# A change to a kernel

A Trainium2 kernel in raw Bass. Each change is traced through the code before it is run; then its result is given, and at the end why.

## The inputs

From the reference program:

~~~python
kernel_name = 'mk_xattn_ffn_d2_seqx_r8_8733a9'
~~~

The reference program's inputs, by name, type and shape:

~~~text
x: float32 [8, 128, 128]
ctx_1024: float32 [8, 128, 128]
L0_xattn_wqg: float32 [128]
L0_xattn_bqg: float32 [128]
L0_xattn_wkg: float32 [128]
L0_xattn_bkg: float32 [128]
L0_xattn_wvg: float32 [128]
L0_xattn_bvg: float32 [128]
L0_xattn_wql: float32 [128]
L0_xattn_bql: float32 [128]
L0_xattn_wkl: float32 [128]
L0_xattn_bkl: float32 [128]
L0_xattn_wvl: float32 [128]
L0_xattn_bvl: float32 [128]
L0_xattn_wp: float32 [128]
L0_xattn_bp: float32 [128]
L0_ffn_sim_matrix: float32 [128, 16]
L0_ffn_gates: float32 [16]
L0_ffn_q_proj: float32 [16, 128, 64]
L0_ffn_k_proj: float32 [16, 128, 64]
L0_ffn_v_proj: float32 [16, 128, 64]
L0_ffn_o_proj: float32 [16, 64, 128]
L1_xattn_Wk: float32 [128, 128]
L1_xattn_bk: float32 [128]
L1_xattn_Wq: float32 [128, 128]
L1_xattn_bq: float32 [128]
L1_xattn_Wc: float32 [128, 128]
L1_xattn_bc: float32 [128]
L1_ffn_Wg: float32 [128, 8]
L1_ffn_W1: float32 [8, 128, 176]
L1_ffn_W2: float32 [8, 128, 176]
L1_ffn_W3: float32 [8, 176, 128]
L1_ffn_Ws1: float32 [128, 352]
L1_ffn_Ws2: float32 [128, 352]
L1_ffn_Ws3: float32 [352, 128]
~~~

## The kernel

This version passes the check below. Parts that the changes do not touch are left out, as marked.

~~~python
import math
from contextlib import ExitStack
import concourse.bass as bass
from concourse import mybir
F32 = mybir.dt.float32
F32R = mybir.dt.float32r
BF16 = mybir.dt.bfloat16
I32 = mybir.dt.int32
ALU = mybir.AluOpType
ACT = mybir.ActivationFunctionType
AX = mybir.AxisListType
NB = 8
T = 128
C = 128
H0, D0 = 4, 32
E0, HD = 16, 64
H1, D1 = 16, 8
E1, HID = 8, 176
HS = 2 * HID
HALF = NB // 2
EPS = 1e-5
NEG = -1e30
RUP = HS + E1 * HID
NSHARED = HS // 128
NROUTED = E1 * HID // 128
NCH = NSHARED + NROUTED + 1
S0_SCALE = C ** -0.5
A_SCALE = HD ** -0.5
S1_SCALE = D1 ** -0.5
Q3 = 4 * NB + 3
NU = 2 * NB
F4 = Q3 + 23
LAST = F4 + 2 * NCH + 4
ON_POOL = 2 * NCH - 2
WQG, BQG, WQL, BQL, WVG, BVG, WVL, BVL, WP = range(9)
R_BP, R_BC, R_BK, R_BQ = range(4)
def bc(ap, axis, n):
    a = ap.unsqueeze(axis)
    shape = list(a.shape)
    shape[axis] = n
    return a.to_broadcast(shape)
def build(nc, x_d, ctx_d, ctxT_d, cols_d, rows_d, kv_d, wattn_d, wqkv_d, wo_d, wa_d, wb_d, wdn_d, wg_d, out_d):
    starts, ends = {}, {}
    with ExitStack() as ctx:
        def sb(name, shape, dt=F32):
            t = ctx.enter_context(nc.sbuf_tensor(name, shape, dt))
            ends[name] = nc.sbuf_base
            starts[name] = nc.sbuf_base - math.prod(shape[1:]) * mybir.dt.size(dt)
            return t
        def over(name, shape, dt, under, skip=0):
            at = starts[under] + skip
            assert at + math.prod(shape[1:]) * mybir.dt.size(dt) <= ends[under]
            return nc.alloc_sbuf_tensor_at(name, shape, dt, offset=at)
        def sem(name):
            return ctx.enter_context(nc.semaphore(name))
# ... lines 56 to 79 left out
        part8 = sb("part8", [128, E1])
        part4 = sb("part4", [128, 4])
        sel4 = sb("sel4", [128, 4, 128], F32R)
        sel = sb("sel", [128, E0, 128], BF16)
        sel2 = sb("sel2", [128, E0 // 2, 2, HD], BF16)
        selw = sb("selw", [128, E1, HID], BF16)
        st = sb("st", [128, 4, NB, 6])
        mv = sb("mv", [128, 4, NB, 2])
        ve = sb("ve", [128, 4, NB])
        rstd = sb("rstd", [128, 4, NB])
        hn = sb("hn", [128, NB])
        rhn = sb("rhn", [128, NB])
        xna = sb("xna", [T, NB, C])
        xnb = sb("xnb", [T, NB, C])
        xn2T = sb("xn2T", [C, NB, T])
        xn4T = xn2T[:, :, :].rearrange("p b t -> p (b t)")
        kw = sb("kw", [C, 2, 2, HALF, D0])
        kb = sb("kb", [C, 2, D0])
        cm = sb("cm", [C, 2, 2 * HALF])
        cs = sb("cs", [C, 2, 2 * HALF])
        sim2 = sb("sim2", [C, E0])
        simn = sb("simn", [C, E0])
        sgate = sb("sgate", [128, E0])
        lg = sb("lg", [T, NB, E0])
        ga = sb("ga", [T, NB, E0])
        f1 = sb("f1", [T, NB, E0])
        f2 = sb("f2", [T, NB, E0])
        gv = sb("gv", [T, 6, NB])
        gin = sb("gin", [T, NB, E0])
        gex = sb("gex", [T, NB, E0])
        rw = sb("rw", [T, NB, E0])
        parts = sb("parts", [T, NB, 128], BF16)
        rwT = sb("rwT", [128, NB, T], BF16)
        wparts = sb("wparts", [T, NB, 128], BF16)
        wT = sb("wT", [128, NB * T], BF16)
        hm = sb("hm", [C, 2, E0, T])
        qk = sb("qk", [T, 2, 2 * HD])
        v2 = sb("v2", [T, 2, 2, HD])
        qkT = sb("qkT", [HD, 2, 2, T])
        s2 = sb("s2", [T, 2, T])
        mx2 = sb("mx2", [T, NB])
        nmx2 = sb("nmx2", [T, NB])
        den2 = sb("den2", [T, NB])
        rden2 = sb("rden2", [T, NB])
        pn = sb("pn", [T, 2, T])
        pT2 = sb("pT2", [T, 2, T])
        aT = sb("aT", [2 * HD, 2, T])
        m16 = sb("m16", [128, E0])
        mixT = sb("mixT", [2 * HD, E0 // 2, T])
        qf = sb("qf", [T, C])
        qsp = sb("qsp", [T, 16, 4, D1])
        ks = sb("ks", [128, NB, 4, T], F32R)
        qs = sb("qs", [128, NB, 4, T], F32R)
        xn3T = sb("xn3T", [C, T])
        vm = sb("vm", [T, 2, H1, 32])
        ksp = sb("ksp", [T, NB * H1, 4, D1])
        exT = sb("exT", [T, 2, 4, 4 * T])
        negm = sb("negm", [T, 2, 4, 4])
        msp = sb("msp", [T, 4, 32])
        mT = sb("mT", [128, 2, T], F32R)
        ysb = sb("ysb", [128, 4, T])
        ry = sb("ry", [T, H1])
        yq = sb("yq", [T, H1, D1])
        yT = sb("yT", [C, 2, T])
        vT = exT[:, 0, :, :].rearrange("p a n -> p (a n)").rearrange("p (v n) -> p v n", v=2)
        bd = exT[:, 1, :, :].rearrange("p a n -> p (a n)").rearrange("p (f v i n) -> p f v i n", f=2, v=2, i=HALF)
        early = hm[:, 1, :, :].rearrange("p e t -> p (e t)")
        sc = early[:, 0:512].rearrange("p (f v i e) -> p f v i e", f=2, v=2, i=HALF)
        sc2 = early[:, 512:1024].rearrange("p (f v i e) -> p f v i e", f=2, v=2, i=HALF)
        ff = hm[:, :, :, :].rearrange("p a e t -> p (a e t)").rearrange("p (k n) -> p k n", n=4 * T)
        gated, hid = ff[:, 0:2, :], ff[:, 2:4, :]
        outT = xna[:, :, :].rearrange("p b c -> p (b c)").rearrange("p (h n) -> p h n", h=2)
        x4hi = over("x4hi", [C, NB * T], F32R, "wqkv")
        x4lo = over("x4lo", [C, NB * T], F32R, "wqkv", 4 * NB * T)
        walo = over("walo", [C, RUP], F32R, "wa")
        wblo = over("wblo", [C, RUP], F32R, "wb")
        wdlo = over("wdlo", [128, NCH, C], F32R, "wdn")
        wparts_up = ks[:, :, :, :].rearrange("p b g t -> p (b g t)")
        wahi, wbhi = wparts_up[:, 0:RUP], wparts_up[:, RUP:2 * RUP]
        wdhi = over("wdhi", [128, NCH, C], F32R, "ksp")
        hparts = qs[:, :, :, :].rearrange("p b g t -> p (b g t)").rearrange("p (k n) -> p k n", n=4 * T)
        hhi, hlo = hparts[:, 0:3, :], hparts[:, 3:6, :]
        psum = ctx.enter_context(nc.psum_tensor("psum", [128, 8, 512], F32))
        PB = [psum[:, i, :] for i in (0, 4, 1, 5, 2, 6, 7, 3)]
        score_pair, turned_pair = psum[:, 0:2, :], psum[:, 2:4, :]
        ld_x = [sem(f"ld_x{i}") for i in range(2)]
        ld_ctx = [sem(f"ld_ctx{i}") for i in range(2)]
        ld_vec = sem("ld_vec")
        ld_ctxT = sem("ld_ctxT")
        ld_attn = sem("ld_attn")
        ld_qkv = sem("ld_qkv")
        ld_o = sem("ld_o")
        ld_up = sem("ld_up")
        ld_dn = sem("ld_dn")
        c_id = sem("c_id"); c_ones = sem("c_ones"); c_pool = sem("c_pool"); pool_step = sem("pool_step")
        c_part = sem("c_part"); c_sel = sem("c_sel")
        zeroed = sem("zeroed")
        dve_step = sem("dve_step")
        ve_ready = sem("ve_ready"); rstd_ready = sem("rstd_ready")
        hn_ready = sem("hn_ready"); rhn_ready = sem("rhn_ready")
        k1_used = sem("k1_used"); s_used = sem("s_used"); x1_ready = sem("x1_ready"); lg_used = sem("lg_used")
        x2_ready = sem("x2_ready"); klo_ready = sem("klo_ready"); khi_ready = sem("khi_ready"); x3_ready = sem("x3_ready"); xbc_ready = sem("xbc_ready")
        nmx_ready = sem("nmx_ready"); mixw_ready = sem("mixw_ready")
        k1_ready = sem("k1_ready"); sim2_ready = sem("sim2_ready"); simsum_ready = sem("simsum_ready")
        ssq_ready = sem("ssq_ready"); simr_ready = sem("simr_ready"); simn_ready = sem("simn_ready")
        egate_ready = sem("egate_ready"); vT_ready = sem("vT_ready")
        xn1_ready = sem("xn1_ready"); s_ready = sem("s_ready"); sc_ready = sem("sc_ready"); sce_ready = sem("sce_ready")
        bd_ready = sem("bd_ready"); att_ready = sem("att_ready")
        xn2_ready = sem("xn2_ready"); xn2T_ps = sem("xn2T_ps"); xn2T_ready = sem("xn2T_ready")
        lg_ps = sem("lg_ps"); gin_ready = sem("gin_ready"); gex_ready = sem("gex_ready")
        parts_ready = sem("parts_ready"); rwT_ps = sem("rwT_ps"); rwT_ready = sem("rwT_ready")
        rb_ready = sem("rb_ready"); hm_ready = sem("hm_ready"); qkv_done = sem("qkv_done")
        qk_ready = sem("qk_ready"); qkT_ps = sem("qkT_ps"); qkT_ready = sem("qkT_ready")
        s2_ps = sem("s2_ps"); s2_ready = sem("s2_ready"); p2_ready = sem("p2_ready"); pn_ready = sem("pn_ready")
        pT2_ps = sem("pT2_ps"); pT2_ready = sem("pT2_ready"); aT_ps = sem("aT_ps"); aT_ready = sem("aT_ready")
        mix_ready = sem("mix_ready"); o_ready = sem("o_ready")
        kp_ready = sem("kp_ready"); ksp_ready = sem("ksp_ready"); ksT_ps = sem("ksT_ps"); ks_ready = sem("ks_ready")
        xn3_ready = sem("xn3_ready"); xn3T_ps = sem("xn3T_ps"); xn3T_ready = sem("xn3T_ready")
        qp_ready = sem("qp_ready"); qsp_ready = sem("qsp_ready"); qsT_ps = sem("qsT_ps"); qs_ready = sem("qs_ready")
        vm_ready = sem("vm_ready")
        s3_ready = sem("s3_ready"); mx3_ready = sem("mx3_ready"); msp_ready = sem("msp_ready")
        mT_ps = sem("mT_ps"); mT_ready = sem("mT_ready"); sT_ready = sem("sT_ready"); ex_ready = sem("ex_ready")
        pv_done = sem("pv_done"); y_ready = sem("y_ready"); z_ps = sem("z_ps"); z_used = sem("z_used"); yT_ps = sem("yT_ps")
        yT_ready = sem("yT_ready"); c_ready = sem("c_ready")
        xn4_ready = sem("xn4_ready"); xn4T_ps = sem("xn4T_ps"); xn4T_ready = sem("xn4T_ready")
        rt_ps = sem("rt_ps"); rt_used = sem("rt_used"); rin_ready = sem("rin_ready"); rex_ready = sem("rex_ready")
        wparts_ready = sem("wparts_ready"); wT_ps = sem("wT_ps"); wT_ready = sem("wT_ready")
        up_ready = sem("up_ready"); gated_ready = sem("gated_ready"); prod_ready = sem("prod_ready")
        hid_ready = sem("hid_ready"); hhi_ready = sem("hhi_ready"); hlo_ready = sem("hlo_ready")
        x4hi_ready = sem("x4hi_ready"); x4lo_ready = sem("x4lo_ready")
        whi_ready = sem("whi_ready"); wlo_ready = sem("wlo_ready"); wdlo_ready = sem("wdlo_ready"); down_done = sem("down_done")
        out_ready = sem("out_ready"); stored = sem("stored")
        def bs(hf):
            return slice(HALF * hf, HALF * hf + HALF)
        def head_rows(h):
            return slice(D0 * h, D0 * h + D0)
        def chunk_rows(ch):
            return min(128, RUP - 128 * ch)
        def is_routed(k):
            return NSHARED <= k % NCH < NSHARED + NROUTED
        def n_routed(k):
            return NROUTED * (k // NCH) + min(max(k % NCH + 1 - NSHARED, 0), NROUTED)
        def routed_chunk(r):
            return (r - 1) // NROUTED * NCH + NSHARED + (r - 1) % NROUTED
        def tail(hf):
            return Q3 + 2 * (HALF * hf + HALF - 1) + 10
        def quarter(j):
            return slice(32 * j, 32 * j + 32)
        def score_bank(j):
            return 2 * (j % 2)
        def turned_score_bank(j):
            return 4 + 3 * (j % 2)
        def key_bank(hf):
            return 0 if hf else 5
        def turned_key_bank(b):
            return (6, 7, 7, 3, 7, 3, 7, 3)[b]
        def keys_of(hf):
            return slice(HALF * H1 * hf, HALF * H1 * hf + HALF * H1)
        def query_bank(b):
            return 7 if b < HALF else 6
        def router_bank(hf):
            return 5 if hf else 6
        def weights_in(hf):
            return tail(hf) + 9
        def b_read(eng, k):
            if is_routed(k):
                eng.wait_ge(prod_ready, n_routed(k))
            else:
                eng.wait_ge(hid_ready, k + 1)
# ... lines 249 to 273 left out
            def link(ins):
                steps[0] += 1
                ins.then_inc(pool_step, 1)
                pool.wait_ge(pool_step, steps[0])
# ... lines 278 to 282 left out
            def power(dst, src, signal):
                nc.gpsimd.tensor_tensor(dst, src, m16[:, 0:src.shape[1]], ALU.pow).then_inc(signal, 1)
            def rstd_of(n, k, b0, b1):
                pool.wait_ge(ve_ready, n)
                power(rstd[:, k, b0:b1], ve[:, k, b0:b1], rstd_ready)
# ... lines 288 to 305 left out
            def fill_vm(b):
                if b >= 2:
                    pool.wait_ge(pv_done, b - 1)
                nc.gpsimd.tensor_copy(vm[:, b % 2, :, 0:D1], cx[:, b, :].rearrange("p (h i) -> p h i", i=D1)).then_inc(vm_ready, 1)
            def add_bc(b):
                pool.wait_ge(xn3_ready, b + 1)
                nc.gpsimd.tensor_tensor(xr[:, b, :], xr[:, b, :], rows[:, R_BC, :], ALU.add).then_inc(xbc_ready, 1)
# ... lines 313 to 319 left out
            def low_part(dst, src, hi):
                return nc.gpsimd.tensor_tensor(dst, src, hi.bitcast(F32), ALU.subtract)
            def split_x4(hf):
                cols4 = slice(512 * hf, 512 * hf + 512)
                pool.wait_ge(x4hi_ready, hf + 1)
                low_part(x4lo[:, cols4], xn4T[:, cols4], x4hi[:, cols4]).then_inc(x4lo_ready, 1)
            def split_up(ch):
                c = slice(128 * ch, 128 * ch + chunk_rows(ch))
                pool.wait_ge(whi_ready, ch + 1)
                low_part(walo[:, c], wa[:, c], wahi[:, c])
                low_part(wblo[:, c], wb[:, c], wbhi[:, c]).then_inc(wlo_ready, 1)
            def split_hidden(k):
                n = chunk_rows(k % NCH)
                pool.wait_ge(hhi_ready, k + 1)
                if k >= 3:
                    pool.wait_ge(down_done, k - 2)
                low_part(hlo[0:n, k % 3, :], hid[0:n, k % 2, :], hhi[0:n, k % 3, :]).then_inc(hlo_ready, 1)
            for s in range(Q3, LAST):
                for b in range(NB):
                    if s == Q3 + 2 * b + 8:
                        rstd_of(5 + NB + b, 3, b, b + 1)
                    if b >= 2 and s == Q3 + 2 * b + 2:
                        fill_vm(b)
                for hf in range(2):
                    if s == tail(hf):
                        split_x4(hf)
                if 0 <= s - F4 + 3 < NCH:
                    split_up(s - F4 + 3)
                if 0 <= s - F4 - 1 < ON_POOL:
                    split_hidden(s - F4 - 1)
        @block.scalar
        def _(act):
            act.dma_start(colsim[:, :], cols_d).then_inc(ld_vec, 16)
            for h in range(H0):
                act.dma_start(kv[head_rows(h), :, :].rearrange("p v e -> p (v e)"), kv_d[h, :].partition_broadcast(D0)).then_inc(ld_vec, 16)
            act.wait_ge(ld_vec, 16 * 6)
            nc.scalar.activation(sgate[:, :], gates[:, :], ACT.Exp, scale=-1.0).then_inc(egate_ready, 1)
            def scaled_values(v, w, b):
                act.wait_ge(ld_ctxT, 16)
                nc.scalar.activation(vT[:, v, :], cxT[:, :], ACT.Identity, bias=cols[:, b:b + 1],
                                     scale=cols[:, w:w + 1]).then_inc(vT_ready, 1)
            def exp_channels(hf):
                act.wait_ge(sc_ready, hf + 1)
                nc.scalar.activation(sc2[:, hf, :, :, :], sc[:, hf, :, :, :], ACT.Exp, scale=S0_SCALE).then_inc(sce_ready, 1)
            def take_xn2T(hf):
                act.wait_ge(xn2T_ps, hf + 1)
                nc.scalar.activation(xn2T[:, bs(hf), :].rearrange("p b t -> p (b t)"), PB[6 + hf][:, :], ACT.Copy).then_inc(xn2T_ready, 1)
            def gate_exp(hf):
                act.wait_ge(gin_ready, hf + 1)
                nc.scalar.activation(gex[:, 0:HALF, :], gin[:, 0:HALF, :], ACT.Exp).then_inc(gex_ready, 1)
            def take_rwT(hf):
                act.wait_ge(rwT_ps, hf + 1)
                nc.scalar.activation(rwT[:, bs(hf), :].rearrange("p b t -> p (b t)"), PB[7 if hf else 2][:, 0:256].bitcast(BF16), ACT.Copy).then_inc(rwT_ready, 1)
            def high_keys(hf):
                act.wait_ge(kp_ready, hf + 1)
                nc.scalar.activation(ksp[:, keys_of(hf), 0:4:2, :].bitcast(F32R), bc(PB[key_bank(hf)][:, :].rearrange("p (h d) -> p h d", d=D1), 2, 2),
                                     ACT.Copy).then_inc(khi_ready, 1)
            def repeat_low_keys(hf):
                act.wait_ge(klo_ready, hf + 1)
                nc.scalar.activation(ksp[:, keys_of(hf), 3, :], ksp[:, keys_of(hf), 1, :], ACT.Copy).then_inc(ksp_ready, 1)
            def take_ks(b):
                act.wait_ge(ksT_ps, b + 1)
                nc.scalar.activation(ks[:, b, :, :].rearrange("p g t -> p (g t)"), PB[turned_key_bank(b)][:, :], ACT.Copy).then_inc(ks_ready, 1)
            scaled_values(0, WVG, BVG)
            exp_channels(0)
            scaled_values(1, WVL, BVL)
            high_keys(0)
            high_keys(1)
            act.wait_ge(c_part, 1)
            nc.scalar.activation(identb[:, :], ident[:, :], ACT.Copy)
            nc.scalar.activation(sel[:, :, :], bc(part16[:, :], 2, 128), ACT.Copy).then_inc(c_sel, 1)
            repeat_low_keys(0)
            take_ks(0)
            take_ks(1)
            take_xn2T(0)
            exp_channels(1)
            repeat_low_keys(1)
            for b in range(2, NB):
                take_ks(b)
            gate_exp(0)
            take_rwT(0)
            def wide_marks():
                nc.scalar.activation(sel2[:, :, :, :].rearrange("p r j d -> p (r j) d"), bc(part16[:, :], 2, HD), ACT.Copy)
                nc.scalar.activation(selw[:, :, :], bc(part8[:, :], 2, HID), ACT.Copy).then_inc(c_sel, 1)
                nc.scalar.activation(sel4[:, :, :], bc(part4[:, :], 2, 128), ACT.Copy).then_inc(c_sel, 1)
            def take_qkv(b):
                act.wait_ge(qkv_done, 4 * b + 4)
                if b >= 2:
                    act.wait_ge(aT_ps, b - 1)
                bank = PB[0 if b % 2 == 0 else 2]
                nc.scalar.activation(qk[:, b % 2, :], bank[:, 0:2 * HD], ACT.Copy)
                nc.scalar.activation(v2[:, b % 2, :, :], bc(bank[:, 2 * HD:3 * HD], 1, 2), ACT.Copy).then_inc(qk_ready, 1)
            def take_qkT(b):
                act.wait_ge(qkT_ps, b + 1)
                if b >= 2:
                    act.wait_ge(s2_ps, b - 1)
                nc.scalar.activation(qkT[:, b % 2, :, :].rearrange("p a t -> p (a t)"), PB[1][0:HD, 0:2 * T], ACT.Copy).then_inc(qkT_ready, 1)
            def exp2(b):
                act.wait_ge(s2_ready, b + 1)
                act.wait_ge(nmx_ready, b + 1)
                if b >= 2:
                    act.wait_ge(pT2_ps, b - 1)
                nc.scalar.activation(pn[:, b % 2, :], s2[:, b % 2, :], ACT.Exp, bias=nmx2[:, b:b + 1], scale=A_SCALE,
                                     accum_out=den2[:, b:b + 1]).then_inc(p2_ready, 1)
            def take_pT(b):
                act.wait_ge(pT2_ps, b + 1)
                if b >= 2:
                    act.wait_ge(aT_ps, b - 1)
                nc.scalar.activation(pT2[:, b % 2, :], PB[3][:, 0:T], ACT.Copy).then_inc(pT2_ready, 1)
            def take_aT(b):
                act.wait_ge(aT_ps, b + 1)
                if b >= 2:
                    act.wait_ge(mix_ready, 2 * (b - 1))
                nc.scalar.activation(aT[:, b % 2, :], PB[3][:, 0:T], ACT.Copy).then_inc(aT_ready, 1)
            def take_xn3T(b):
                act.wait_ge(xn3T_ps, b + 1)
                if b >= 1:
                    act.wait_ge(qp_ready, b)
                nc.scalar.activation(xn3T[:, :], PB[query_bank(b)][:, 0:T], ACT.Copy).then_inc(xn3T_ready, 1)
            def take_qs(b):
                act.wait_ge(qsT_ps, b + 1)
                nc.scalar.activation(qs[:, b, :, :].rearrange("p g t -> p (g t)"), PB[query_bank(b)][:, :], ACT.Copy).then_inc(qs_ready, 1)
            def exp3(h):
                b, p = h // 2, h % 2
                act.wait_ge(sT_ready, h + 1)
                if b >= 2:
                    act.wait_ge(pv_done, b - 1)
                nc.scalar.activation(exT[:, b % 2, 2 * p:2 * p + 2, :], turned_pair, ACT.Exp).then_inc(ex_ready, 1)
            def take_mT(b):
                act.wait_ge(mT_ps, b + 1)
                if b >= 2:
                    act.wait_ge(sT_ready, 2 * (b - 1))
                nc.scalar.activation(mT[:, b % 2, :], PB[1][:, 0:T], ACT.Copy).then_inc(mT_ready, 1)
            def take_y(b):
                act.wait_ge(pv_done, b + 1)
                if b >= 1:
                    act.wait_ge(z_ps, b)
                nc.scalar.activation(ysb[:, :, :].rearrange("p g t -> p (g t)"), PB[3][:, :], ACT.Copy).then_inc(y_ready, 1)
            def take_yT(b):
                act.wait_ge(yT_ps, b + 1)
                if b >= 2:
                    act.wait_ge(c_ready, b - 1)
                nc.scalar.activation(yT[:, b % 2, :], PB[5][:, 0:T], ACT.Copy).then_inc(yT_ready, 1)
            def take_xn4T(hf):
                act.wait_ge(xn4T_ps, hf + 1)
                nc.scalar.activation(xn4T[:, 512 * hf:512 * hf + 512], PB[router_bank(hf)][:, :], ACT.Copy).then_inc(xn4T_ready, 1)
                act.wait_ge(xn4T_ready, hf + 1)
                nc.scalar.activation(x4hi[:, 512 * hf:512 * hf + 512], xn4T[:, 512 * hf:512 * hf + 512], ACT.Copy).then_inc(x4hi_ready, 1)
            def high_weights(ch):
                n = chunk_rows(ch)
                c = slice(128 * ch, 128 * ch + n)
                if ch == 0:
                    act.wait_ge(ld_up, 48)
                    act.wait_ge(ld_dn, 32)
                    act.wait_ge(ksT_ps, NB)
                    act.wait_ge(sT_ready, NU)
                nc.scalar.activation(wahi[:, c], wa[:, c], ACT.Copy)
                nc.scalar.activation(wbhi[:, c], wb[:, c], ACT.Copy)
                nc.scalar.activation(wdhi[0:n, ch, :], wdn[0:n, ch, :], ACT.Copy).then_inc(whi_ready, 1)
            def high_hidden(k):
                n = chunk_rows(k % NCH)
                act.wait_ge(hid_ready, k + 1)
                if k >= 3:
                    act.wait_ge(down_done, k - 2)
                nc.scalar.activation(hhi[0:n, k % 3, :], hid[0:n, k % 2, :], ACT.Copy).then_inc(hhi_ready, 1)
            def router_exp(hf):
                act.wait_ge(rin_ready, hf + 1)
                nc.scalar.activation(gex[:, 0:HALF, 0:E1], gin[:, 0:HALF, 0:E1], ACT.Exp).then_inc(rex_ready, 1)
            def take_wT(hf):
                act.wait_ge(wT_ps, hf + 1)
                nc.scalar.activation(wT[:, 512 * hf:512 * hf + 512], PB[router_bank(hf)][:, 0:256].bitcast(BF16), ACT.Copy).then_inc(wT_ready, 1)
            def silu(k):
                act.wait_ge(up_ready, k + 1)
                if k >= 2:
                    b_read(act, k - 2)
                n = chunk_rows(k % NCH)
                nc.scalar.activation(gated[0:n, k % 2, :], PB[0 if k % 2 == 0 else 2][0:n, :], ACT.Silu).then_inc(gated_ready, 1)
            def result(hf):
                act.wait_ge(down_done, NCH * (hf + 1))
                nc.scalar.activation(outT[:, hf, :], PB[5 if hf else 6][:, :], ACT.Copy).then_inc(out_ready, 1)
            for s in range(LAST):
                if s - F4 in (NCH + 3, 2 * NCH + 3):
                    result(0 if s - F4 == NCH + 3 else 1)
                if s == 1:
                    wide_marks()
                if s == 4:
                    take_xn2T(1)
                if s == 13:
                    take_rwT(1)
                for b in reversed(range(NB)):
                    if s == 4 * b + 4:
                        take_qkv(b)
                    if s == 4 * b + 5:
                        take_qkT(b)
                    if s == 4 * b + 7:
                        exp2(b)
                    if s == 4 * b + 9:
                        take_pT(b)
                    if s == 4 * b + 10:
                        take_aT(b)
                    if s == 4 * b + 16:
                        take_xn3T(b)
                    if s == 4 * b + 19:
                        take_qs(b)
                if s == 10:
                    gate_exp(1)
                if 0 <= s - Q3 - 3 < NU:
                    exp3(s - Q3 - 3)
                for b in range(NB):
                    if s == Q3 + 2 * b + 5:
                        take_y(b)
                    if s == Q3 + 2 * b + 7:
                        take_yT(b)
                    if s == Q3 + 2 * b + 2:
                        take_mT(b)
                for hf in range(2):
                    if s == tail(hf):
                        take_xn4T(hf)
                    if s == tail(hf) + 5:
                        router_exp(hf)
                    if s == weights_in(hf):
                        take_wT(hf)
                if 0 <= s - F4 + 3 < NCH:
                    high_weights(s - F4 + 3)
                if 0 <= s - F4 < 2 * NCH:
                    silu(s - F4)
                if 0 <= s - F4 - 1 < 2 * NCH:
                    high_hidden(s - F4 - 1)
        @block.vector
        def _(dve):
            steps = [0]
            def link(ins):
                steps[0] += 1
                ins.then_inc(dve_step, 1)
                dve.wait_ge(dve_step, steps[0])
            V = nc.vector
            def stats(k, b0, b1):
                for b in range(b0, b1):
                    ins = V.bn_stats(st[:, k, b, :], xr[:, b, :])
                link(ins)
                for b in range(b0, b1):
                    ins = V.bn_aggr(mv[:, k, b, :], st[:, k, b, :])
                link(ins)
                V.tensor_scalar(ve[:, k, b0:b1], mv[:, k, b0:b1, 1], EPS, None, ALU.add).then_inc(ve_ready, 1)
            def normalise(dst, k, b0, b1, n, signal):
                dve.wait_ge(rstd_ready, n)
                for b in range(b0, b1):
                    ins = V.tensor_scalar(dst[:, b, :], xr[:, b, :], mv[:, k, b, 0:1], rstd[:, k, b:b + 1],
                                          ALU.subtract, ALU.mult)
                ins.then_inc(signal, 1)
            def greatest(l, vi, e, n):
                link(V.tensor_reduce(gv[:, vi, 0:n], l, AX.X, ALU.max))
                link(V.tensor_tensor(ga[:, 0:n, 0:e], l, bc(gv[:, vi, 0:n], 2, e), ALU.is_equal))
            def earliest(f, vi, e, n):
                link(V.tensor_tensor(ga[:, 0:n, 0:e], ga[:, 0:n, 0:e], bc(order[:, E0 - e:E0], 1, n), ALU.mult))
                link(V.tensor_reduce(gv[:, vi, 0:n], ga[:, 0:n, 0:e], AX.X, ALU.max))
                link(V.tensor_tensor(f, ga[:, 0:n, 0:e], bc(gv[:, vi, 0:n], 2, e), ALU.is_equal))
# ... lines 577 to 616 left out
            def sim_norm():
                dve.wait_ge(simsum_ready, 1)
                V.tensor_scalar(sim2[:, :], PB[7][:, 0:E0], 1e-24, None, ALU.max).then_inc(ssq_ready, 1)
            def gate_levels():
                dve.wait_ge(egate_ready, 1)
                link(V.tensor_scalar(sgate[:, :], sgate[:, :], 1.0, None, ALU.add))
                V.reciprocal(sgate[:, :], sgate[:, :])
# ... lines 624 to 657 left out
            def low_keys(hf):
                dve.wait_ge(khi_ready, hf + 1)
                V.tensor_tensor(ksp[:, keys_of(hf), 1, :], PB[key_bank(hf)][:, :].rearrange("p (h d) -> p h d", d=D1),
                                ksp[:, keys_of(hf), 0, :], ALU.subtract).then_inc(klo_ready, 1)
            def channel_softmax(hf):
                w = sc[:, hf, :, :, :].rearrange("p v i e -> p (v i) e")
                e = sc2[:, hf, :, :, :].rearrange("p v i e -> p (v i) e")
                dve.wait_ge(zeroed, 1)
                dve.wait_ge(sce_ready, hf + 1)
                link(V.tensor_reduce(cs[:, hf, :], e, AX.X, ALU.add))
                link(V.reciprocal(cs[:, hf, :], cs[:, hf, :]))
                link(V.scalar_tensor_tensor(out=w, in0=e, scalar=wp2[:, 0:1], in1=bc(cs[:, hf, :], 2, D0), op0=ALU.mult, op1=ALU.mult))
            def turn_heads(hf):
                w = sc[:, hf, :, :, :].rearrange("p v i e -> p (v i) e")
                for h in range(H0):
                    r = head_rows(h)
                    ins = V.transpose(bd[r, hf, :, :, r].rearrange("p v i e -> p (v i) e"), w[r, :, :])
                ins.then_inc(bd_ready, 1)
            def after_channels(hf):
                dve.wait_ge(att_ready, hf + 1)
                x = xr[:, bs(hf), :].rearrange("p b c -> p (b c)")
                V.tensor_tensor(x, x, PB[4 + hf][:, :], ALU.add).then_inc(x1_ready, 1)
                dve.wait_ge(x1_ready, hf + 1)
                stats(1, HALF * hf, HALF * hf + HALF)
            def norms(hf):
                n = hn[:, bs(hf)]
                link(V.tensor_tensor(n, rstd[:, 1, bs(hf)], rstd[:, 1, bs(hf)], ALU.mult))
                link(V.scalar_tensor_tensor(out=n, in0=n, scalar=float(C), in1=mv[:, 1, bs(hf), 1], op0=ALU.mult, op1=ALU.mult))
                V.tensor_scalar(n, n, 1e-24, None, ALU.max).then_inc(hn_ready, 1)
            def gate(hf, step):
                l, g0, mark = lg[:, 0:HALF, :], gv[:, 0, 0:HALF], f1[:, 0:HALF, :]
                if step == 0:
                    dve.wait_ge(lg_ps, hf + 1)
                    dve.wait_ge(rhn_ready, hf + 1)
                    V.tensor_tensor(l, PB[5 if hf else 1][:, 0:HALF * E0].rearrange("p (b e) -> p b e", e=E0),
                                    bc(rhn[:, bs(hf)], 2, E0), ALU.mult).then_inc(lg_used, 1)
                    dve.wait_ge(lg_used, hf + 1)
                    link(V.tensor_tensor(l, l, bc(sgate[:, :], 1, HALF), ALU.subtract))
                two_best(E0, HALF, step)
                if step == 4:
                    link(V.tensor_scalar(gv[:, 1, 0:HALF], g0, 0.0, None, ALU.is_le))
                    link(V.tensor_tensor(mark, mark, bc(gv[:, 1, 0:HALF], 2, E0), ALU.mult))
                    link(V.scalar_tensor_tensor(out=f2[:, 0:HALF, :], in0=l, scalar=0.0, in1=mark, op0=ALU.is_gt, op1=ALU.max))
                    link(V.tensor_scalar(g0, g0, 0.0, None, ALU.max))
                    V.scalar_tensor_tensor(out=gin[:, 0:HALF, :], in0=l, scalar=0.0, in1=bc(g0, 2, E0),
                                           op0=ALU.max, op1=ALU.subtract).then_inc(gin_ready, 1)
                if step == 5:
                    dve.wait_ge(gex_ready, hf + 1)
                    weigh(E0, HALF, f2[:, 0:HALF, :])
                if step == 6:
                    dve.wait_ge(zeroed, 2)
                    three_parts(E0, HALF, parts, HALF * hf).then_inc(parts_ready, 1)
# ... lines 710 to 738 left out
            for step in range(7):
                gate(0, step)
            def scale_hidden(i):
                b, q = i // 4, i % 4
                dve.wait_ge(rb_ready, i + 1)
                if i >= 8:
                    dve.wait_ge(qkv_done, i - 7)
                V.tensor_tensor(hm[:, b % 2, 4 * q:4 * q + 4, :], bc(xn2T[:, b, :], 1, 4),
                                PB[4 if i % 2 == 0 else 6][:, :].rearrange("p (e t) -> p e t", e=4), ALU.mult).then_inc(hm_ready, 1)
            def split(src, dst, hi, lo):
                s4 = bc(src[:, :].rearrange("p (h d) -> p h d", d=D1), 2, 2)
                link(V.tensor_copy(dst[:, :, hi, :].bitcast(F32R), s4))
                return V.tensor_tensor(dst[:, :, lo, :], s4, dst[:, :, hi, :], ALU.subtract)
# ... lines 752 to 764 left out
            def softmax2_norm(b):
                dve.wait_ge(p2_ready, b + 1)
                link(V.reciprocal(rden2[:, b:b + 1], den2[:, b:b + 1]))
                V.tensor_scalar(pn[:, b % 2, :], pn[:, b % 2, :], rden2[:, b:b + 1], None, ALU.mult).then_inc(pn_ready, 1)
            def mix(b, i):
                dve.wait_ge(mixw_ready, 2 * b + i + 1)
                dve.wait_ge(aT_ready, b + 1)
                if b >= 1:
                    dve.wait_ge(o_ready, b)
                V.tensor_tensor(mixT[:, 4 * i:4 * i + 4, :], bc(aT[:, b % 2, :], 1, 4),
                                PB[5][:, :].rearrange("p (r t) -> p r t", r=4), ALU.mult).then_inc(mix_ready, 1)
            def after_mixture(b):
# ... lines 777 to 780 left out
            def softmax3(h):
                b, p = h // 2, h % 2
                dve.wait_ge(s3_ready, h + 1)
                if b >= 2:
                    dve.wait_ge(msp_ready, b - 1)
                V.tensor_reduce(negm[:, b % 2, 2 * p:2 * p + 2, :], score_pair.rearrange("p j (g k) -> p j g k", g=4),
                                AX.X, ALU.max, negate=True).then_inc(mx3_ready, 1)
# ... lines 788 to 802 left out
            def after_attention(b):
                dve.wait_ge(c_ready, b + 1)
                dve.wait_ge(xbc_ready, b + 1)
                V.tensor_tensor(xr[:, b, :], xr[:, b, :], PB[5][:, 0:C], ALU.add).then_inc(x3_ready, 1)
                dve.wait_ge(x3_ready, b + 1)
                stats(3, b, b + 1)
            def route(hf, step):
                if step == 0:
                    dve.wait_ge(rt_ps, hf + 1)
                    V.tensor_copy(lg[:, 0:HALF, 0:E1], PB[router_bank(hf)][:, 0:HALF * E1].rearrange("p (b e) -> p b e", e=E1)).then_inc(rt_used, 1)
                    dve.wait_ge(rt_used, hf + 1)
                two_best(E1, HALF, step)
                if step == 3:
                    V.tensor_tensor(gin[:, 0:HALF, 0:E1], lg[:, 0:HALF, 0:E1], bc(gv[:, 0, 0:HALF], 2, E1), ALU.subtract).then_inc(rin_ready, 1)
            def route_weights(hf, step):
                if step == 0:
                    dve.wait_ge(rex_ready, hf + 1)
                    weigh(E1, HALF, f1[:, 0:HALF, 0:E1])
                if step == 1:
                    dve.wait_ge(zeroed, 3)
                    three_parts(E1, HALF, wparts, HALF * hf).then_inc(wparts_ready, 1)
            def hidden(k):
                ch = k % NCH
                n = chunk_rows(ch)
                bank = PB[7 if k % 2 == 0 else 1][0:n, :]
                dve.wait_ge(gated_ready, k + 1)
                if k >= 2:
                    dve.wait_ge(hlo_ready, k - 1)
                if not is_routed(k):
                    V.tensor_tensor(hid[0:n, k % 2, :], gated[0:n, k % 2, :], bank, ALU.mult).then_inc(hid_ready, 1)
                    return
                V.tensor_tensor(hid[:, k % 2, :], gated[:, k % 2, :], bank, ALU.mult).then_inc(prod_ready, 1)
                dve.wait_ge(prod_ready, n_routed(k))
                V.tensor_tensor(hid[:, k % 2, :], hid[:, k % 2, :], PB[3 if n_routed(k) % 2 == 1 else 4][:, :], ALU.mult).then_inc(hid_ready, 1)
            def low_down(ch):
                n = chunk_rows(ch)
                dve.wait_ge(whi_ready, ch + 1)
                V.tensor_tensor(wdlo[0:n, ch, :], wdn[0:n, ch, :], wdhi[0:n, ch, :].bitcast(F32), ALU.subtract).then_inc(wdlo_ready, 1)
            def low_hidden(k):
                n = chunk_rows(k % NCH)
                dve.wait_ge(hhi_ready, k + 1)
                dve.wait_ge(down_done, k - 2)
                dve.wait_ge(hlo_ready, k)
                V.tensor_tensor(hlo[0:n, k % 3, :], hid[0:n, k % 2, :], hhi[0:n, k % 3, :].bitcast(F32), ALU.subtract).then_inc(hlo_ready, 1)
            scale_hidden(0)
            scale_hidden(1)
            dve.wait_ge(c_pool, 3)
            for s in range(LAST):
                for b in reversed(range(NB)):
                    if s == 4 * b + 7:
                        softmax2_max(b)
                    if s == 4 * b + 8:
                        softmax2_norm(b)
                    if s == 4 * b + 11:
                        mix(b, 0)
                    if s == 4 * b + 12:
                        mix(b, 1)
                    if s == 4 * b + 14:
                        after_mixture(b)
                    if s == 4 * b + 15:
                        normalise(xna, 2, b, b + 1, 5 + b, xn3_ready)
                    if s == 4 * b + 18:
                        split_q(b)
                if s + 2 < 4 * NB:
                    scale_hidden(s + 2)
                if s == 0:
                    channel_softmax(1)
                if s == 1:
                    turn_heads(1)
                if s == 2:
                    after_channels(1)
                if s == 3:
                    normalise(xnb, 1, HALF, NB, 4, xn2_ready)
                    norms(1)
                if 6 <= s < 13:
                    gate(1, s - 6)
                if 0 <= s - Q3 < NU:
                    softmax3(s - Q3)
                for b in range(NB):
                    if s == Q3 + 2 * b + 1:
                        split_m(b)
                    if s == Q3 + 2 * b + 6:
                        divide(b)
                    if s == Q3 + 2 * b + 8:
                        after_attention(b)
                    if s == Q3 + 2 * b + 9:
                        normalise(xnb, 3, b, b + 1, 5 + NB + b, xn4_ready)
                for hf in range(2):
                    if 0 <= s - tail(hf) - 1 < 4:
                        route(hf, s - tail(hf) - 1)
                    if 0 <= s - tail(hf) - 6 < 2:
                        route_weights(hf, s - tail(hf) - 6)
                if 0 <= s - F4 < 2 * NCH:
                    hidden(s - F4)
                if 0 <= s - F4 + 2 < NCH:
                    low_down(s - F4 + 2)
                if ON_POOL <= s - F4 - 1 < 2 * NCH:
                    low_hidden(s - F4 - 1)
        @block.tensor
        def _(pe):
            mm = nc.tensor.matmul
            tr = nc.tensor.transpose
            pe.wait_ge(c_ones, 1)
            def sum_keys(hf):
                pe.wait_ge(ld_ctx[hf], 16)
                for i in range(HALF):
                    b = HALF * hf + i
                    for h in range(H0):
                        r = head_rows(h)
                        last = mm(PB[1 + 2 * hf][r, D0 * i:D0 * i + D0], ones[:, 0:D0], cx[:, b, r], start=True, stop=True)
                last.then_inc(k1_ready, 1)
            def sum_queries(hf):
                pe.wait_ge(xn1_ready, hf + 1)
                for i in range(HALF):
                    b = HALF * hf + i
                    for h in range(H0):
                        r = head_rows(h)
                        mm(PB[2 * hf][r, D0 * i:D0 * i + D0], xna[:, b, r], cx[:, b, r], start=True, stop=True)
                        last = mm(PB[2 * hf][r, HALF * D0 + i:HALF * D0 + i + 1], xna[:, b, r], ones[:, 0:1], start=True, stop=True)
                last.then_inc(s_ready, 1)
            def add_rows(bank, r):
                pe.wait_ge(ld_vec, 16 * 6)
                pe.wait_ge(c_id, 1)
                mm(bank[:, :], ident[:, :], bc(rows[:, r, :], 1, HALF), start=True, stop=False)
            def project_keys(hf):
                if hf == 1:
                    pe.wait_ge(s_used, 1)
                add_rows(PB[key_bank(hf)], R_BK)
                pe.wait_ge(ld_attn, 16)
                pe.wait_ge(ld_ctxT, 16)
                for i in range(HALF):
                    b = HALF * hf + i
                    last = mm(PB[key_bank(hf)][:, C * i:C * i + C], cxT[:, T * b:T * b + T], wattn[:, 0, :], start=False, stop=(i == HALF - 1))
                last.then_inc(kp_ready, 1)
            def turn_keys(b):
                if b == 1:
                    pe.wait_ge(ssq_ready, 1)
                if b == 2:
                    pe.wait_ge(ks_ready, 2)
                if b == 3:
                    pe.wait_ge(k1_used, 2)
                if b >= 4:
# ... lines 945 to 950 left out
            def attend_channels(hf):
                pe.wait_ge(bd_ready, hf + 1)
                for i in range(HALF):
                    b = HALF * hf + i
                    for v in range(2):
                        last = mm(PB[4 + hf][:, C * i:C * i + C], vT[:, v, T * b:T * b + T], bd[:, hf, v, i, :],
                                  start=False, stop=(v == 1 and i == HALF - 1))
                last.then_inc(att_ready, 1)
            def turn_x2(hf):
                pe.wait_ge(ks_ready, 7 if hf else 1)
                pe.wait_ge(xn2_ready, hf + 1)
                for i in range(HALF):
                    last = tr(PB[6 + hf][:, T * i:T * i + T], xnb[:, HALF * hf + i, :], ident[:, :])
                last.then_inc(xn2T_ps, 1)
            def gate_logits(hf):
                if hf:
                    pe.wait_ge(x1_ready, 2)
                else:
                    pe.wait_ge(k1_used, 1)
                pe.wait_ge(xn2T_ready, hf + 1)
                for i in range(HALF):
                    last = mm(PB[5 if hf else 1][:, E0 * i:E0 * i + E0], xn2T[:, HALF * hf + i, :], simn[:, :], start=True, stop=True)
                last.then_inc(lg_ps, 1)
            def turn_rw(hf):
                if hf:
                    pe.wait_ge(xn2T_ready, 2)
                else:
                    pe.wait_ge(s_used, 2)
                pe.wait_ge(parts_ready, hf + 1)
                for i in range(HALF):
                    last = tr(PB[7 if hf else 2][:, 0:256].bitcast(BF16)[:, T * i:T * i + T], parts[:, HALF * hf + i, :], identb[:, :])
                last.then_inc(rwT_ps, 1)
# ... lines 983 to 1004 left out
            def spread(i):
                b, q = i // 4, i % 4
                pe.wait_ge(rwT_ready, b // HALF + 1)
                if i == 0:
                    pe.wait_ge(x1_ready, 1)
                if i == 1:
                    pe.wait_ge(xn2T_ready, 1)
                if i >= 2:
                    pe.wait_ge(hm_ready, i - 1)
                for e in range(4):
                    last = mm(PB[4 if i % 2 == 0 else 6][:, T * e:T * e + T], sel[:, 4 * q + e, :], rwT[:, b, :],
                              start=True, stop=True)
                last.then_inc(rb_ready, 1)
            def project(i):
# ... lines 1019 to 1026 left out
                for e in range(4 * q, 4 * q + 4):
                    last = mm(bank[:, 0:3 * HD], hm[:, b % 2, e, :], wqkv[:, e, :], start=(e == 0), stop=(e == E0 - 1))
                last.then_inc(qkv_done, 1)
            def turn_qk(b):
# ... lines 1031 to 1037 left out
            def scores2(b):
                pe.wait_ge(qkT_ready, b + 1)
                mm(PB[1][:, 0:T], qkT[:, b % 2, 0, :], qkT[:, b % 2, 1, :], start=True, stop=True).then_inc(s2_ps, 1)
# ... lines 1041 to 1047 left out
            def attend2(b):
                pe.wait_ge(pT2_ready, b + 1)
                mm(PB[3][:, 0:T], v2[:, b % 2, :, :].rearrange("p j d -> p (j d)"), pT2[:, b % 2, :], start=True, stop=True).then_inc(aT_ps, 1)
# ... lines 1051 to 1063 left out
            def project_o(b):
# ... lines 1065 to 1067 left out
                for r in range(E0 // 2):
                    last = mm(PB[5][:, 0:C], mixT[:, r, :], wo[:, r, :], start=(r == 0), stop=(r == E0 // 2 - 1))
                last.then_inc(o_ready, 1)
            def turn_x3(b):
# ... lines 1072 to 1079 left out
            def project_q(b):
                pe.wait_ge(xn3T_ready, b + 1)
                mm(PB[query_bank(b)][:, 0:C], xn3T[:, :], wattn[:, 1, :], start=True, stop=True).then_inc(qp_ready, 1)
# ... lines 1083 to 1145 left out
            def project_c(b):
                pe.wait_ge(yT_ready, b + 1)
                mm(PB[5][:, 0:C], yT[:, b % 2, :], wattn[:, 2, :], start=True, stop=True).then_inc(c_ready, 1)
# ... lines 1149 to 1157 left out
            def router(hf):
                pe.wait_ge(xn4T_ready, hf + 1)
                if hf == 0:
                    pe.wait_ge(ld_up, 48)
                for i in range(HALF):
                    b = HALF * hf + i
                    last = mm(PB[router_bank(hf)][:, E1 * i:E1 * i + E1], xn4T[:, T * b:T * b + T], wg[:, :], start=True, stop=True)
                last.then_inc(rt_ps, 1)
            def turn_w(hf):
                pe.wait_ge(rt_used, hf + 1)
                pe.wait_ge(wparts_ready, hf + 1)
                for i in range(HALF):
                    last = tr(PB[router_bank(hf)][:, 0:256].bitcast(BF16)[:, T * i:T * i + T], wparts[:, HALF * hf + i, :], identb[:, :])
                last.then_inc(wT_ps, 1)
            def up(k):
                hf, ch = k // NCH, k % NCH
                n = chunk_rows(ch)
                c0 = 128 * ch
                cols4 = slice(512 * hf, 512 * hf + 512)
                def three(bank, hi, lo):
                    for j, (w, x) in enumerate(((hi, x4hi), (hi, x4lo), (lo, x4hi))):
                        last = mm(bank[0:n, :], w[:, c0:c0 + n], x[:, cols4], start=(j == 0), stop=(j == 2))
                    return last
                if k < 2:
                    pe.wait_ge(mx3_ready, NU)
                    pe.wait_ge(ex_ready, NU)
                    if k == 1:
                        pe.wait_ge(mT_ready, NB)
                else:
                    pe.wait_ge(gated_ready, k - 1)
                    b_read(pe, k - 2)
                pe.wait_ge(x4lo_ready, hf + 1)
                if hf == 0:
                    pe.wait_ge(wlo_ready, ch + 1)
                three(PB[0 if k % 2 == 0 else 2], wahi, walo)
                last = three(PB[7 if k % 2 == 0 else 1], wbhi, wblo)
                if is_routed(k):
                    r = n_routed(k)
                    if r == 1:
                        pe.wait_ge(z_used, NB)
                    if r >= 3:
                        pe.wait_ge(hid_ready, routed_chunk(r - 2) + 1)
                    pe.wait_ge(wT_ready, hf + 1)
                    last = mm(PB[3 if r % 2 == 1 else 4][:, :], selw[:, :, :].rearrange("p e j -> p (e j)")[:, c0 - 128 * NSHARED:c0 - 128 * NSHARED + 128],
                              wT[:, 512 * hf:512 * hf + 512], start=True, stop=True)
                last.then_inc(up_ready, 1)
            def down(k):
                hf, ch = k // NCH, k % NCH
                n = chunk_rows(ch)
                bank = PB[5 if hf else 6]
                pe.wait_ge(hhi_ready, k + 1)
                if ch == 0:
                    pe.wait_ge(wT_ready, hf + 1)
                if hf == 0:
                    pe.wait_ge(wdlo_ready, ch + 1)
                for j, (w, h) in enumerate(((wdhi, hhi), (wdlo, hhi), (wdhi, hlo))):
                    if j == 2:
                        pe.wait_ge(hlo_ready, k + 1)
                    last = mm(bank[:, :], w[0:n, ch, :], h[0:n, k % 3, :], start=(ch == 0 and j == 0), stop=(ch == NCH - 1 and j == 2))
                last.then_inc(down_done, 1)
                if ch == 0:
                    pe.wait_ge(x3_ready, HALF * (hf + 1))
                    for i in range(HALF):
                        mm(bank[:, T * i:T * i + T], xr[:, HALF * hf + i, :], ident[:, :], start=False, stop=False)
            spread(0)
            spread(1)
            for s in range(LAST):
                if s == 2:
                    attend_channels(1)
                if s == 4:
                    turn_x2(1)
                if s == 5:
                    gate_logits(1)
                if s == 13:
                    turn_rw(1)
                for b in reversed(range(NB)):
                    if s == 4 * b + 5:
                        turn_qk(b)
                    if s == 4 * b + 6:
                        scores2(b)
                    if s == 4 * b + 9:
                        turn_p(b)
                    if s == 4 * b + 10:
                        attend2(b)
                    if s == 4 * b + 11:
                        spread_pairs(b, 0)
                    if s == 4 * b + 12:
                        spread_pairs(b, 1)
                    if s == 4 * b + 13:
                        project_o(b)
                    if s == 4 * b + 16:
                        turn_x3(b)
                    if s == 4 * b + 17:
                        project_q(b)
                    if s == 4 * b + 19:
                        turn_q(b)
                if s + 2 < 4 * NB:
                    spread(s + 2)
                if s < 4 * NB:
                    project(s)
                if 0 <= s - Q3 < NU:
                    scores3(s - Q3)
                if 0 <= s - Q3 - 3 < NU:
                    turned_scores(s - Q3 - 3)
                for b in range(NB):
                    if s == Q3 + 2 * b + 5:
                        attend3(b)
                    if s == Q3 + 2 * b + 6:
                        turn_y(b)
                    if s == Q3 + 2 * b + 7:
                        turn_divided(b)
                    if s == Q3 + 2 * b + 8:
                        project_c(b)
                    if s == Q3 + 2 * b + 2:
                        turn_m(b)
                for hf in range(2):
                    if s == tail(hf):
                        turn_x4(hf)
                    if s == tail(hf) + 1:
                        router(hf)
                    if s == weights_in(hf):
                        turn_w(hf)
                if 0 <= s - F4 < 2 * NCH:
                    up(s - F4)
                if 0 <= s - F4 - 3 < 2 * NCH:
                    down(s - F4 - 3)
def kernel(**inputs):
    import numpy as np
    import concourse.bacc as bacc
    from concourse.bass_utils import run_bass_kernel_spmd
    a = {k: np.asarray(v) for k, v in inputs.items()}
    xa, fa, xb, fb = "L0_xattn_", "L0_ffn_", "L1_xattn_", "L1_ffn_"
    ctx = a["ctx_1024"]
    kvecs = np.stack([a[xa + n] for n in ("wkg", "bkg", "wkl", "bkl")])
    first = 128 * NSHARED
    laid = {
        "x": a["x"].transpose(1, 0, 2),
        "ctx": ctx.transpose(1, 0, 2),
        "ctxT": ctx.reshape(NB * T, C).T,
        "cols": np.stack([a[xa + n] for n in ("wqg", "bqg", "wql", "bql", "wvg", "bvg", "wvl", "bvl", "wp")] + list(a[fa + "sim_matrix"].T), axis=1),
# ... lines 1298 to 1309 left out
    for name, v in laid.items():
        v = np.ascontiguousarray(v)
        arrays[f"{name}_dram"] = v
        args.append(nc.dram_tensor(f"{name}_dram", v.shape, mybir.dt.from_np(v.dtype), kind="ExternalInput").ap())
    out = nc.dram_tensor("out_dram", (C, NB * T), F32, kind="ExternalOutput").ap()
# ... lines 1315 to 1318 left out
~~~

## The check

Each version is built for the chip and then run in the instruction-level simulator with its race detector on. The run must end, and the outputs must be finite and agree with the reference within bounds. A version can fail by a data race, a semaphore race, a deadlock, NaN or inf, wrong values, a read of memory that it has not written, or a refusal by the build. The simulator fills memory that was never written with NaN and refuses most reads of bytes that still belong to an earlier tile.

## Change 1, to the kernel above

~~~diff
--- before.py
+++ after.py
@@ -394,9 +394,11 @@
             take_xn2T(0)
             exp_channels(1)
             repeat_low_keys(1)
-            for b in range(2, NB):
+            for b in range(2, 5):
                 take_ks(b)
             gate_exp(0)
+            for b in range(5, NB):
+                take_ks(b)
             take_rwT(0)
             def wide_marks():
                 nc.scalar.activation(sel2[:, :, :, :].rearrange("p r j d -> p (r j) d"), bc(part16[:, :], 2, HD), ACT.Copy)
@@ -502,9 +504,9 @@
                     result(0 if s - F4 == NCH + 3 else 1)
                 if s == 1:
                     wide_marks()
-                if s == 4:
+                if s == 5:
                     take_xn2T(1)
-                if s == 13:
+                if s == 12:
                     take_rwT(1)
                 for b in reversed(range(NB)):
                     if s == 4 * b + 4:
@@ -869,13 +871,15 @@
                     channel_softmax(1)
                 if s == 1:
                     turn_heads(1)
-                if s == 2:
+                if s == 3:
                     after_channels(1)
-                if s == 3:
+                if s == 4:
                     normalise(xnb, 1, HALF, NB, 4, xn2_ready)
                     norms(1)
-                if 6 <= s < 13:
-                    gate(1, s - 6)
+                if s == 6:
+                    gate(1, 0)
+                if 6 <= s < 12:
+                    gate(1, s - 5)
                 if 0 <= s - Q3 < NU:
                     softmax3(s - Q3)
                 for b in range(NB):
@@ -1222,13 +1226,13 @@
             spread(0)
             spread(1)
             for s in range(LAST):
-                if s == 2:
+                if s == 3:
                     attend_channels(1)
-                if s == 4:
+                if s == 5:
                     turn_x2(1)
-                if s == 5:
+                if s == 6:
                     gate_logits(1)
-                if s == 13:
+                if s == 12:
                     turn_rw(1)
                 for b in reversed(range(NB)):
                     if s == 4 * b + 5:
~~~

### Trace

1. The hunks in order.
 - ACT prologue: `take_ks` for b = 2..4, then `gate_exp(0)`, then `take_ks` for 5..7, then `take_rwT(0)`. It touches ks, gin, gex, `ks_ready`, `gin_ready`, `gex_ready`, and PB[7]/PB[3].
 - ACT loop: `take_xn2T(1)` moves from s=4 to 5 (PB[7], xn2T). `take_rwT(1)` moves from 13 to 12 (PB[7], rwT).
 - DVE loop: `after_channels(1)` 2 to 3 (PB[5], xr, st, mv, ve); `normalise`/`norms(1)` 3 to 4 (xnb, hn); gate(1): steps 0 and 1 both at s=6, steps 2..6 at s=7..11.
 - PE loop: `attend_channels(1)` 2 to 3 (PB[5]), `turn_x2(1)` 4 to 5 (PB[7]), `gate_logits(1)` 5 to 6 (PB[5]), `turn_rw(1)` 13 to 12 (PB[7]).

2. Gate step coverage. The old form ran s-6 for s=6..12, giving 0..6. The new form gives gate(1,0) at s=6, then s-5 for s=6..11, giving 1..6. Every step runs once and in order, so `lg_used`, `gin_ready` and `parts_ready` each still reach 2.

3. Does running steps 0 and 1 back to back lose a needed gap between DVE instructions? The body of `two_best` is left out. `for step in range(7): gate(0, step)` runs the same steps with nothing between them, on the same scratch and with the same calls, so no step boundary needs a filler. The printed helpers `greatest` and `earliest` use `link` on every instruction.

4. Channel chain for half 1. DVE s=1 `turn_heads(1)` gives `bd_ready` 2. PE s=3 `attend_channels(1)` waits for it, then gives `att_ready` 2. DVE s=3 first runs `scale_hidden(5)`, which waits `rb_ready` 6 from PE `spread(5)`, later in PE's s=3. That spread waits `hm_ready` 4, from `scale_hidden(3)` at DVE s=1. DVE then meets `att_ready` 2 and runs the add and stats. No cycle.

5. Are the operands of the later `attend_channels(1)` overwritten meanwhile? sc and sc2 lie in hm[:, 1], and `scale_hidden(4)` at s=2 writes hm[:, 1, 0:4], which is all 512 columns of sc. The read of sc is in `turn_heads(1)` at s=1, and that has not moved. The matmul reads bd and vT, which lie in exT, first rewritten by `exp3` at s=Q3+3=38. Those bytes are safe.

6. Accumulation in PB[5] (physical bank 6). `attend_channels(1)` uses `start=False`, so the has_written bits and seed must survive from the prologue. The Trainium skill's PSUM page says a `first_mm` clears only its own bank and quadrants. PE work in s=2 is `spread(4)` into PB[4] (bank 2) and `project(2)` into the b=0 bank, read as PB[0] by `take_qkv`. Neither is bank 6. One more iteration leaves the seed intact.

7. Normalising half 1. DVE s=4 waits `rstd_ready` 4, which needs the `ve_ready` 4 given at s=3. The Pool lines that consume it are partly left out, but the order of stats calls is unchanged: the next is `after_mixture(0)` at s=14. `norms(1)` then gives `hn_ready` 2. PE s=5 `turn_x2(1)` waits `ks_ready` 7 and `xn2_ready` 2. PE s=4's `spread(6)` waits `hm_ready` 5, from DVE s=2, so PE reaches s=5.

8. ACT at s=5 blocks on `xn2T_ps` 2 before `take_qkT(0)`. PE s=5 issues `turn_x2(1)` before `turn_qk(0)`, and ACT s=4 is `take_qkv(0)` on `qkv_done` 4, given by PE's s=3 project. PE s=6 `gate_logits(1)` then gets `xn2T_ready` 2 and `x1_ready` 2. `scores2(0)` follows with `qkT_ready` 1 from ACT s=5.

9. DVE s=6: `scale_hidden(8)` waits `rb_ready` 9, from PE s=6 after `gate_logits(1)`; gate(1,0) waits `lg_ps` 2 and `rhn_ready` 2. Both are supplied. May `spread_pairs(0,0)` overwrite the PB[5] logits? Its waits are left out, but PE at s=10 has passed `pT2_ready` 1. That depends on DVE `softmax2_norm(0)` at s=8, queued after gate(1,0) and its `lg_used` 2 wait. The read is complete by then.

10. Late gate steps. Step 4 at DVE s=9 gives `gin_ready` 2. ACT s=10 runs `take_aT(0)` (PE s=10), then `gate_exp(1)`. Step 5 at DVE s=10 waits `gex_ready` 2. Step 6 at s=11 gives `parts_ready` 2, after `mix(0,0)` on PE's and ACT's work of s=10 and 11. PE s=12 `turn_rw(1)` waits for that, and ACT s=12 takes it. `spread(16)` at PE s=14 needs `rwT_ready` 2, which is available.

11. PB[7] (bank 3) users: `turn_x2(1)`, read under `xn2T_ps` 2; `turn_rw(1)` waits `xn2T_ready` 2, so the ACT read is finished; `turn_x3(0)` at s=16 comes after `spread(16)` has waited `rwT_ready` 2. No bank conflict arises. xn2T's upper half is first read by `scale_hidden(16)`, behind `rb_ready` 17, which follows `rwT_ready` 2 and so `xn2T_ready` 2.

12. Prologue data hazards. `gate_exp(0)` reads gin under `gin_ready` 1 and writes gex; take_ks writes ks only. Could PE have relied on `parts_ready` 1 to imply that all key copies were done? `turn_rw(0)` writes PB[2], not a key bank. The first spread waits `rwT_ready` 1, still after `take_ks(7)` in ACT order and so after its read in that strict FIFO queue. `turn_p(0)`, whose output bank is PB[3], comes later still. That dependence holds.

13. Prologue deadlock question. `turned_key_bank` alternates 7,3,7,3 for b=4..7, so `turn_keys(7)` should need the copy of b=5. ACT now waits `gin_ready` 1 before that copy. `gin_ready` needs `lg_ps` 1 from `gate_logits(0)`, whose printed waits are `k1_used` 1 and `xn2T_ready` 1, both obtainable before `take_ks(2)`. A cycle exists only if PE queues `gate_logits(0)` behind `turn_keys(7)`, or DVE queues gate(0) behind something needing the last copies. PE's prologue (983 to 1004) and the waits of `turn_keys` for b >= 4 are left out, so the order cannot be settled. The printed waits allow the early placement, and no printed line forces the late one.

14. Weighing. The loop shifts move producers and consumers together, and all their waits are satisfiable. No new race or stale read was found. The riskiest new access is ACT's early `gate_exp(0)`, closed for data by `act.wait_ge(gin_ready, hf + 1)`; its only open danger is a hang through the unseen PE or DVE order. The forecast is a pass, with deadlock as the residual.

Verdict before the run: it passes the check (chance of passing: 80 in 100).

### Result

The version failed with a data race.

~~~text
RaceCondition: Single-core race (core 0)
WRITE(hm) without proper synchronization with prior op READ(hm) which is DVE instruction #132, but this WRITE is only synchronized with DVE instructions through #130.
Prior Instruction I-1082 : DVE StreamTranspose out=[dt.float32@exT_set+3072:[[4096, 32], [128, 8], [1, 32]]] in=[dt.float32@hm_set+2304:[[4096, 32], [1, 256]]] 
Current Instruction I-1087 : DVE TensorTensor wait:S[rb_ready]>=5 out=[dt.float32@hm_set+2048:[[4096, 128], [1, 512]]] in=[dt.float32@xn2T_set+128:[[1024, 128], [0, 4], [1, 128]], dt.float32@psum_set+1024:[[4096, 128], [1, 512]]] op=AluOpType.mult  update:S[hm_ready]++1
~~~

## Trying a fix

The write is `scale_hidden(4)` at DVE s=2: it waits `rb_ready` 5 and fills hm[:, 1, 0:4], elements 2048 to 2559. The earlier read, #132, is the head 0 transpose of `turn_heads(1)` at s=1; it takes 256 elements from 2304, half 1 of `sc`. Only its fourth transpose raises `bd_ready`. Before the change, PE at s=2 ran `attend_channels(1)`, with its wait for `bd_ready` 2, ahead of `spread(4)`, so `rb_ready` 5 implied that the transposes had finished. The PE hunk from s=2 to 3 puts `spread(4)` first; its own wait, `hm_ready` 3, reaches only `scale_hidden(2)`. Step 5 saw the overlap but took issue order for completion. One repair is to supply completion of all four transposes before the write. A direct DVE wait does so, keeps the new PE schedule and also covers `scale_hidden(5)` to `scale_hidden(7)`.

~~~diff
--- before.py
+++ after.py
@@ -744,4 +744,6 @@
                 b, q = i // 4, i % 4
                 dve.wait_ge(rb_ready, i + 1)
+                if i == 4:
+                    dve.wait_ge(bd_ready, 2)
                 if i >= 8:
                     dve.wait_ge(qkv_done, i - 7)
~~~

`turn_heads(1)` is queued on DVE at s=1, before the new wait at s=2, and needs nothing later, so `bd_ready` reaches 2 without a cycle. It never exceeds 2, and no count changes. The wait orders every write to hm[:, 1] after the transposes. The remaining risk is another ordering that the moved PE, ACT or DVE stages had supplied, above all in left-out waits; the printed chains show none, so a pass is likely. Chance of passing: 87 in 100.

The patched version passed the check.

The run confirms that the added `bd_ready` wait removes the reported race and that the early `gate_exp(0)` does not hang; the patched version was not run on a chip. It cures the fault and keeps each moved stage. It gives up any overlap of the transposes with `scale_hidden(4)`; a wait in `spread(4)` would also do. "The wait orders every write to hm[:, 1] after the transposes" is false: `exp_channels(1)` and `channel_softmax(1)` write there earlier, as the transposes need.

## Why change 1 failed

The deciding rule comes from the race check: an earlier DVE read must be covered by synchronisation before a DVE write reuses its bytes, and DVE order alone does not count. In the passing kernel the cover was indirect: `pe.wait_ge(bd_ready, hf + 1)` stood on PE's queue in front of the spread that `scale_hidden(4)` waits for.

Neither version was run on a chip, and harm there looks unlikely. VectorE is strict FIFO and the DRAIN picture of the Trainium skill's VectorE page starts the next op after the last input is consumed, which favours the read. The same page gives a model of held ops: an op whose output starts in another quadrant than the last output to that memory starts only when every earlier Vector instruction has finished. `scale_hidden(4)` writes from partition 0, and the Vector instruction before it is the transpose of head 3, whose output starts at partition 96. By that model it is held, so the chip would already keep this order; the patch makes it explicit with a semaphore, as the check requires.

The trace in hindsight. Step 5 named the overlapping bytes, but closed on "The read of sc is in `turn_heads(1)` at s=1, and that has not moved". What had moved was the wait that ordered the read. The printed code showed this: `turn_heads` ends in `ins.then_inc(bd_ready, 1)`, not `link`, and before the patch the one printed waiter was `attend_channels`.

Step 14's "No new race or stale read was found" and its pass forecast inherit the error. Its claim that "The loop shifts move producers and consumers together" is false as well: `attend_channels(1)` moved, while `turn_heads(1)`, `spread(4)` and `scale_hidden(4)` stayed. The riskiest new access was therefore not the early `gate_exp(0)`.

Step 4 checked `bd_ready` for a cycle, not for what it protected. Step 11 says that the upper half of xn2T is first read by `scale_hidden(16)`. That is false: `gate_logits(1)` reads it on PE at s=6, behind its own wait for `xn2T_ready` 2, so no race follows. Step 13 left a hang open; the patched version keeps the early `gate_exp(0)` and passed, so the left-out order does not close that cycle.

To carry over. When a change moves a semaphore wait past another instruction on the same queue, list every later increment of that queue that used to imply the wait, and recheck each reuse of memory that relied on it. That includes a reuse by the engine that did the earlier read.
